# A change to a kernel

A Trainium2 kernel in raw Bass. Each change is traced through the code before it is run; then its result is given, and at the end why.

## The inputs

From the reference program:

~~~python
kernel_name = 'mk_xattn_ffn_d1_seqx_r8_5e5ba4'
~~~

The reference program's inputs, by name, type and shape:

~~~text
x: float32 [4, 256, 256]
ctx_512: float32 [4, 256, 64]
L0_xattn_Wq: float32 [64, 64]
L0_xattn_Wk: float32 [64, 64]
L0_xattn_gamma_raw: float32 []
L0_ffn_gate_w: float32 [256, 8]
L0_ffn_fc1_w: float32 [8, 256, 256]
L0_ffn_fc1_b: float32 [8, 256]
L0_ffn_fc2_w: float32 [8, 256, 256]
L0_ffn_fc2_b: float32 [8, 256]
L0_ffn_alpha: float32 [8]
~~~

## The kernel

This version passes the check below. Parts that the changes do not touch are left out, as marked.

~~~python
from contextlib import ExitStack
from math import pi
from statistics import NormalDist
import concourse.bass as bass
from concourse import mybir
P = 128
ALU = mybir.AluOpType
ACT = mybir.ActivationFunctionType
AX = mybir.AxisListType
F32 = mybir.dt.float32
F32R = mybir.dt.float32r
U32 = mybir.dt.uint32
I32 = mybir.dt.int32
TOP_K_RATIO = 0.3
HEADS = 4
LN_EPS = 1e-5
REPLACED = -3.0e38
ROUNDS = 3
GUESS_SHARE = 0.985
DAMPING = 0.9
EARLY = 2
B2_AFTER = 1
LAG = 2
def small_columns(experts, chunks):
    return [("gamma", 1), ("alpha", experts), ("gate_w", chunks * experts), ("b1", experts * chunks),
            ("identity", P), ("expert", experts), ("above", 8 * ROUNDS)]
def xattn_moe_program(nc, x, attn, small, w, b2, out):
    HID = x.shape[2]
    D = attn.shape[0]
    TOKENS = attn.shape[1] - 2 * D
    EXPERTS = w.shape[1]
    N = HID
    BATCHES = TOKENS // N
    TILES = N // P
    CH = HID // P
    STEPS = BATCHES * EXPERTS
    SIM_SCALE = 1.0 / ((D // HEADS) ** 0.5 * HEADS)
    TOP_K = max(1, int(N * TOP_K_RATIO))
    ALL_ROUNDS = (TOP_K + 7) // 8
    LAST = (TOP_K - 1) % 8
    WINDOW = 8 * ROUNDS
    MIDDLE = TOP_K - (WINDOW + 1) / 2
    Z = GUESS_SHARE * NormalDist().inv_cdf(1 - (MIDDLE + 0.5) / N)
    SIGMA = (pi / 2) ** 0.5 / N ** 2
    PER_COUNT = DAMPING * SIGMA / (N * NormalDist().pdf(Z))
    with ExitStack() as ctx:
        def sb(name, shape, dt=F32):
            return ctx.enter_context(nc.sbuf_tensor(name, shape, dt))
        def bank(name):
            return ctx.enter_context(nc.psum_tensor(name, [P, 512], F32))
        def sem(name):
            return ctx.enter_context(nc.semaphore(name))
        attn_sb = sb("attn_sb", [D, 2 * D + TOKENS])
        wq_sb, wk_sb, ctx_sb = attn_sb[:, 0:D], attn_sb[:, D:2 * D], attn_sb[:, 2 * D:]
        x_sb = sb("x_sb", [P, BATCHES, TILES, HID])
        small_sb = sb("small_sb", [P, small.shape[1]])
        cut = {}
# ... lines 58 to 63 left out
        gate_sb = cut["gate_w"].rearrange("p (c e) -> p c e", c=CH)
        b1_sb = cut["b1"].rearrange("p (e c) -> p e c", c=CH)
        w_sb = sb("w_sb", [P, EXPERTS, 2, CH, HID])
        b2_sb = sb("b2_sb", [EXPERTS, HID])
        gate_hi = sb("gate_hi", [P, CH, EXPERTS], F32R)
        gate_lo = sb("gate_lo", [P, CH, EXPERTS], F32R)
        w_hi = sb("w_hi", [P, EXPERTS, 2, CH, HID], F32R)
        w_lo = sb("w_lo", [P, EXPERTS, 2, CH, HID], F32R)
        m_sb = sb("m_sb", [D, D])
        u_sb = sb("u_sb", [D, TOKENS])
        sim = sb("sim", [P, BATCHES, TILES, N])
# ... lines 75 to 92 left out
        threshold = sb("threshold", [P, TILES])
        half = sb("half", [P, BATCHES, TILES, N])
# ... lines 95 to 101 left out
        stats2 = sb("stats2", [P, TILES, 6])
        mv2 = sb("mv2", [P, BATCHES, TILES, 2])
        veps2 = sb("veps2", [P, BATCHES, TILES])
        rstd2 = sb("rstd2", [P, BATCHES, TILES])
        neg_half = sb("neg_half", [P, TILES])
        x1 = sb("x1", [P, BATCHES, TILES, HID])
        xn = sb("xn", [P, TILES, HID])
        xt_hi = sb("xt_hi", [P, 2, CH, N], F32R)
        xt_lo = sb("xt_lo", [P, 2, CH, N], F32R)
        logits = sb("logits", [P, TILES, EXPERTS])
        best = sb("best", [P, TILES, 8])
        best_at = sb("best_at", [P, TILES, 8], U32)
        best_f = sb("best_f", [P, TILES, 2])
# ... lines 115 to 126 left out
        p_s = bank("p_s")
        p_a = bank("p_a")
        p_x = bank("p_x")
        p_g = bank("p_g")
        def tiled(b):
            return b[:, :].rearrange("p (t n) -> p t n", t=TILES)
        attn_in = sem("attn_in")
# ... lines 134 to 137 left out
        w_in = [sem(f"w_in{e}") for e in range(EXPERTS)]
        out_done = [sem(f"out_done{b}") for b in range(BATCHES)]
        m_ready = sem("m_ready")
        m_copied = sem("m_copied")
        u_ready = sem("u_ready")
        u_copied = sem("u_copied")
        sim_ready = sem("sim_ready")
        sim_copied = sem("sim_copied")
        gam_th = sem("gam_th")
        gam_ready = sem("gam_ready")
# ... lines 148 to 161 left out
        masked = sem("masked")
# ... lines 163 to 171 left out
        base_ready = sem("base_ready")
        base_sum = sem("base_sum")
        x1_ready = sem("x1_ready")
        ln2_stats = sem("ln2_stats")
        ln2_agg = sem("ln2_agg")
        ln2_veps = sem("ln2_veps")
        ln2_rstd = sem("ln2_rstd")
        xn_ready = sem("xn_ready")
        xn_t = sem("xn_t")
        xt_hi_ready = sem("xt_hi_ready")
        xt_lo_ready = sem("xt_lo_ready")
        gate_hi_ready = sem("gate_hi_ready")
        gate_lo_ready = sem("gate_lo_ready")
# ... lines 185 to 190 left out
        comb_t_ready = sem("comb_t_ready")
        b2_ready = sem("b2_ready")
        const_set = sem("const_set")
        w_hi_ready = sem("w_hi_ready")
        w_lo_ready = sem("w_lo_ready")
        w_lo_early = sem("w_lo_early")
        h_ready = sem("h_ready")
# ... lines 198 to 203 left out
        U_BANKS = (p_a, p_x, p_y[0], p_y[1])
        SIM_BANKS = ((p_s, p_h[0]), (p_h[1],) * TILES, (p_g,) * TILES, (p_s,) * TILES)
# ... lines 206 to 225 left out
        def _(pe):
            def u_of(b):
                nc.tensor.matmul(U_BANKS[b][0:D, 0:N], m_sb[:], ctx_sb[:, b * N:(b + 1) * N], start=True,
                                 stop=True).then_inc(u_ready, 1)
            def sim_of(b):
                pe.wait_ge(u_copied, b + 1)
                if b == BATCHES - 1:
                    pe.wait_ge(sim_copied, 1)
                for t in range(TILES):
                    n0 = b * N + t * P
                    nc.tensor.matmul(tiled(SIM_BANKS[b][t])[:, t, :], u_sb[:, n0:n0 + P],
                                     ctx_sb[:, b * N:(b + 1) * N], start=True, stop=True).then_inc(sim_ready, 1)
            def similarities():
                pe.wait_ge(attn_in, 16)
                nc.tensor.matmul(p_g[0:D, 0:D], wq_sb, wk_sb, start=True, stop=True).then_inc(m_ready, 1)
                pe.wait_ge(m_copied, 1)
                u_of(0)
                sim_of(0)
                pe.wait_ge(ctx_in, 16)
                for b in range(1, BATCHES):
                    u_of(b)
                for b in range(1, BATCHES):
                    sim_of(b)
            def sum_missed(b):
                pe.wait_ge(missed_ready, b + 1)
                if b == 0:
                    pe.wait_ge(u_copied, BATCHES)
                else:
                    pe.wait_ge(x1_ready, b)
                nc.tensor.matmul(p_a[0:1, 0:TILES], ones[:], missed[:], start=True, stop=True).then_inc(missed_sum, 1)
            def transpose_masked(b):
                pe.wait_ge(masked, b + 1)
                for t in range(TILES):
                    for r in range(TILES):
                        last = nc.tensor.transpose(tiled(p_a)[:, t, r * P:(r + 1) * P],
                                                   half[:, b, r, t * P:(t + 1) * P], ident_sb)
                last.then_inc(masked_t, 1)
            def transpose_xn(b):
                pe.wait_ge(xn_ready, b + 1)
                if b >= 1:
                    pe.wait_ge(xt_lo_ready, b)
                for k in range(CH):
                    for t in range(TILES):
                        last = nc.tensor.transpose(tiled(p_x)[:, k, t * P:(t + 1) * P],
                                                   xn[:, t, k * P:(k + 1) * P], ident_sb)
                last.then_inc(xn_t, 1)
            def gate(b):
                if b == 0:
                    pe.wait_ge(gate_lo_ready, 1)
                else:
                    pe.wait_ge(comb_t_ready, b)
                for t in range(TILES):
                    dst = p_g[:, t * EXPERTS:(t + 1) * EXPERTS]
                    trio = [(v, g, k) for v, g in ((xt_hi, gate_hi), (xt_hi, gate_lo), (xt_lo, gate_hi))
                            for k in range(CH)]
                    for n, (v, g, k) in enumerate(trio):
                        last = nc.tensor.matmul(dst, v[:, b % 2, k, t * P:(t + 1) * P], g[:, k, :],
                                                start=n == 0, stop=n == len(trio) - 1)
                last.then_inc(logits_ready, 1)
            def transpose_comb(b):
                pe.wait_ge(comb_ready, b + 1)
                for t in range(TILES):
                    last = nc.tensor.transpose(p_g[0:EXPERTS, 64 + t * P:64 + (t + 1) * P], comb[:, b, t, :],
                                               ident_sb)
                last.then_inc(comb_tr, 1)
            def bias_sums(b):
                pe.wait_ge(comb_t_ready, b + 1)
                if b == 0:
                    pe.wait_ge(b2_in, 16)
                else:
                    pe.wait_ge(b2_added, b)
                for t in range(TILES):
                    last = nc.tensor.matmul(tiled(p_s)[:, t, :], comb_t[:, t, :], b2_sb[:], start=True, stop=True)
                last.then_inc(b2_ready, 1)
            def up(s):
                b, e = divmod(s, EXPERTS)
                if b == 0:
                    wait_for_weights(e)
                if s >= 2:
                    pe.wait_ge(h_act_ready, s - 1)
                else:
                    pe.wait_ge(sim_copied, BATCHES * TILES)
                for c in range(CH):
                    dst = tiled(p_h[s % 2])[:, c, :]
                    trio = [(w_, v, k) for w_, v in ((w_hi, xt_hi), (w_lo, xt_hi), (w_hi, xt_lo)) for k in range(CH)]
                    for n, (w_, v, k) in enumerate(trio):
                        last = nc.tensor.matmul(dst, w_[:, e, 0, k, c * P:(c + 1) * P], v[:, b % 2, k, :],
                                                start=n == 0, stop=n == len(trio) - 1)
                last.then_inc(h_ready, 1)
            def wait_for_weights(e):
                if e < EARLY:
                    pe.wait_ge(w_lo_early, e + 1)
                else:
                    pe.wait_ge(w_lo_ready, e - EARLY + 1)
            def down(s):
                b, e = divmod(s, EXPERTS)
# ... lines 322 to 335 left out
            for s in range(STEPS + LAG):
                b, e = divmod(s, EXPERTS)
                more = b + 1 < BATCHES
                if s < STEPS:
                    if e == 0:
                        pe.wait_ge(xt_lo_ready, b + 1)
                        gate(b)
                    up(s)
                    if e == 2:
                        transpose_comb(b)
                    if e == 3:
                        bias_sums(b)
                if more and e == 3:
                    sum_missed(b + 1)
                if more and e == 5:
                    transpose_masked(b + 1)
                if more and e == 7:
                    transpose_xn(b + 1)
                if s >= LAG:
                    down(s - LAG)
        @block.scalar
        def _(act):
            def u_copy(b):
                act.wait_ge(u_ready, b + 1)
                nc.scalar.activation(u_sb[:, b * N:(b + 1) * N], U_BANKS[b][0:D, 0:N], ACT.Copy,
                                     scale=SIM_SCALE).then_inc(u_copied, 1)
            def sim_copy(b):
                for t in range(TILES):
                    act.wait_ge(sim_ready, 1 + t if b == 0 else (b + 1) * TILES)
                    nc.scalar.activation(sim[:, b, t], tiled(SIM_BANKS[b][t])[:, t, :], ACT.Copy,
                                         accum_out=row_sum[:, b, t:t + 1]).then_inc(sim_copied, 1)
            def spread_of(b):
                act.wait_ge(sim_copied, (b + 1) * TILES)
                for t in range(TILES):
                    last = nc.scalar.activation(act_waste[:, t], sim[:, b, t], ACT.Abs, scale=-float(N),
                                                bias=row_sum[:, b, t:t + 1], accum_out=spread[:, b, t:t + 1])
                last.then_inc(spread_ready, 1)
            def signs_of(b):
                act.wait_ge(guess_ready, b + 1)
                for t in range(TILES):
                    last = nc.scalar.activation(act_waste[:, t], sim[:, b, t], ACT.Sign,
                                                bias=neg_guess[:, b, t:t + 1], accum_out=signs[:, b, t:t + 1])
                last.then_inc(signs_ready, 1)
            def sigmoid(b):
                nc.scalar.activation(half[:, b], sim[:, b], ACT.Tanh, scale=0.5).then_inc(sig_th, 1)
                act.wait_ge(sig_th, b + 1)
                if b == 0:
                    act.wait_ge(gam_ready, 1)
                nc.scalar.activation(half[:, b], half[:, b], ACT.Identity, scale=gam[:, 1:2],
                                     bias=gam[:, 1:2]).then_inc(sig_ready, 1)
            def weight_hi(e):
                act.wait_ge(w_in[e], 16)
                nc.scalar.activation(w_hi[:, e], w_sb[:, e], ACT.Copy).then_inc(w_hi_ready, 1)
            def xt_hi_of(b):
                act.wait_ge(xn_t, b + 1)
                if b >= 2:
                    act.wait_ge(h_ready, (b - 1) * EXPERTS)
                nc.scalar.activation(xt_hi[:, b % 2], tiled(p_x), ACT.Copy).then_inc(xt_hi_ready, 1)
            def gelu(s):
                b, e = divmod(s, EXPERTS)
                act.wait_ge(h_ready, s + 1)
                if s >= 2:
                    act.wait_ge(h_lo_ready, s - 1)
                for c in range(CH):
                    last = nc.scalar.activation(h_act[:, s % 2, c], tiled(p_h[s % 2])[:, c, :], ACT.Gelu,
                                                bias=b1_sb[:, e, c:c + 1])
                last.then_inc(h_act_ready, 1)
            def hidden_hi(s):
                act.wait_ge(h_act_ready, s + 1)
                if s > LAG:
                    act.wait_ge(y_ready, s - LAG)
                nc.scalar.activation(h_hi[:, s % (LAG + 1)], h_act[:, s % 2], ACT.Copy).then_inc(h_hi_ready, 1)
            def comb_copy(b):
                act.wait_ge(comb_tr, b + 1)
                nc.scalar.activation(comb_t[:], p_g[0:EXPERTS, 64:64 + N].rearrange("e (t p) -> e t p", t=TILES),
                                     ACT.Copy).then_inc(comb_t_ready, 1)
            nc.scalar.preload_act_table(ACT.Gelu)
            act.wait_ge(m_ready, 1)
            nc.scalar.activation(m_sb[:], p_g[0:D, 0:D], ACT.Copy).then_inc(m_copied, 1)
            u_copy(0)
            act.wait_ge(small_in, 16)
            nc.scalar.activation(gam[:, 0:1], gamma_sb, ACT.Tanh, scale=0.5).then_inc(gam_th, 1)
            sim_copy(0)
            spread_of(0)
            for b in range(1, BATCHES):
                u_copy(b)
            signs_of(0)
            weight_hi(0)
            sigmoid(0)
            nc.scalar.activation(gate_hi[:], gate_sb, ACT.Copy).then_inc(gate_hi_ready, 1)
            for b in range(1, BATCHES):
                sim_copy(b)
            for e in range(1, EXPERTS - 2):
                weight_hi(e)
            xt_hi_of(0)
            weight_hi(EXPERTS - 2)
            weight_hi(EXPERTS - 1)
            for s in range(STEPS):
                b, e = divmod(s, EXPERTS)
                more = b + 1 < BATCHES
                gelu(s)
                hidden_hi(s)
                if e == 0:
                    act.wait_ge(gap_ready, b + 1)
                    nc.scalar.activation(gap_th[:], gap[:], ACT.Tanh, scale=0.5).then_inc(gap_th_ready, 1)
                    if more:
                        spread_of(b + 1)
                if e == 1 and more:
                    signs_of(b + 1)
                if e == 2:
                    comb_copy(b)
                if e == 3 and more:
                    sigmoid(b + 1)
                if e == 7 and more:
                    xt_hi_of(b + 1)
        @block.gpsimd
        def _(pool):
            def rstd(veps, rs, b, veps_ready, ready):
                pool.wait_ge(veps_ready, b + 1)
                nc.gpsimd.tensor_tensor(rs[:, b, :], veps[:, b, :], neg_half[:], ALU.pow).then_inc(ready, 1)
            def weight_lo(e):
                pool.wait_ge(w_hi_ready, e + 1)
                nc.gpsimd.tensor_tensor(w_lo[:, e], w_sb[:, e], w_hi[:, e], ALU.subtract).then_inc(w_lo_ready, 1)
            def base(b):
                pool.wait_ge(ln1_mul, b + 1)
                for t in range(TILES):
                    last = nc.gpsimd.tensor_scalar(x_sb[:, b, t], x_sb[:, b, t], mul1[:, b, t:t + 1],
                                                   add1[:, b, t:t + 1], ALU.mult, ALU.add)
                last.then_inc(base_ready, 1)
            def add_masked(b):
                pool.wait_ge(masked, b + 1)
                pool.wait_ge(base_ready, b + 1)
                nc.gpsimd.tensor_tensor(x_sb[:, b], x_sb[:, b], half[:, b], ALU.add).then_inc(base_sum, 1)
            def hidden_lo(s):
                pool.wait_ge(h_hi_ready, s + 1)
                if s > LAG:
                    pool.wait_ge(y_ready, s - LAG)
                nc.gpsimd.tensor_tensor(h_lo[:, s % (LAG + 1)], h_act[:, s % 2], h_hi[:, s % (LAG + 1)],
                                        ALU.subtract).then_inc(h_lo_ready, 1)
            nc.gpsimd.memset(neg_half[:], -0.5).then_inc(const_set, 1)
            nc.gpsimd.memset(ones[:], 1.0).then_inc(const_set, 1)
            pool.wait_ge(const_set, 2)
            rstd(veps1, rstd1, 0, ln1_veps, ln1_rstd)
            pool.wait_ge(gate_hi_ready, 1)
            nc.gpsimd.tensor_tensor(gate_lo[:], gate_sb, gate_hi[:], ALU.subtract).then_inc(gate_lo_ready, 1)
            base(0)
            add_masked(0)
            rstd(veps2, rstd2, 0, ln2_veps, ln2_rstd)
            for e in range(EARLY, EARLY + 2):
                weight_lo(e)
            for s in range(STEPS):
                b, e = divmod(s, EXPERTS)
                more = b + 1 < BATCHES
                if b == 0 and EARLY + 2 + e < EXPERTS:
                    weight_lo(EARLY + 2 + e)
                hidden_lo(s)
                if more and e == 1:
                    rstd(veps1, rstd1, b + 1, ln1_veps, ln1_rstd)
                if more and e == 3:
                    base(b + 1)
                if more and e == 4:
                    add_masked(b + 1)
                if more and e == 6:
                    rstd(veps2, rstd2, b + 1, ln2_veps, ln2_rstd)
        @block.vector
        def _(dve):
            def moments(rows, stats_, mv, veps, stats_ready, agg_ready, veps_ready, b):
                for t in range(TILES):
                    last = nc.vector.bn_stats(stats_[:, t, :], rows[:, b, t])
                last.then_inc(stats_ready, 1)
                dve.wait_ge(stats_ready, b + 1)
                for t in range(TILES):
                    last = nc.vector.bn_aggr(mv[:, b, t, :], stats_[:, t, :])
                last.then_inc(agg_ready, 1)
                dve.wait_ge(agg_ready, b + 1)
                nc.vector.tensor_scalar(veps[:, b, :], mv[:, b, :, 1], LN_EPS, None, ALU.add).then_inc(veps_ready, 1)
            def ln1(b):
                dve.wait_ge(x_in[min(b, 1)], 16)
                moments(x_sb, stats, mv1, veps1, ln1_stats, ln1_agg, ln1_veps, b)
            def ln1_affine(b):
                dve.wait_ge(ln1_rstd, b + 1)
                nc.vector.tensor_scalar(mul1[:, b, :], rstd1[:, b, :], gam[:, 2:3], 1.0, ALU.mult, ALU.add)
                nc.vector.scalar_tensor_tensor(add1[:, b, :], mv1[:, b, :, 0], gam[:, 3:4], rstd1[:, b, :], ALU.mult,
                                               ALU.mult).then_inc(ln1_mul, 1)
            def gamma_terms():
                dve.wait_ge(gam_th, 1)
                nc.vector.tensor_scalar(gam[:, 1:2], gam[:, 0:1], 0.125, 0.125, ALU.mult, ALU.add)
                nc.vector.tensor_scalar(gam[:, 2:3], gam[:, 0:1], -0.5, 0.5, ALU.mult, ALU.add)
                nc.vector.tensor_scalar(gam[:, 3:4], gam[:, 0:1], 0.5, -0.5, ALU.mult, ALU.add).then_inc(gam_ready, 1)
                dve.wait_ge(gam_ready, 1)
            def weight_lo(e):
                dve.wait_ge(w_hi_ready, e + 1)
                nc.vector.tensor_tensor(w_lo[:, e], w_sb[:, e], w_hi[:, e], ALU.subtract).then_inc(w_lo_early, 1)
            def first_guess(b):
                nc.vector.tensor_scalar(neg_mean[:], row_sum[:, b, :], -1.0 / N, None, ALU.mult).then_inc(mean_ready, 1)
                dve.wait_ge(mean_ready, b + 1)
                nc.vector.scalar_tensor_tensor(neg_guess[:, b, :], spread[:, b, :], -Z * SIGMA, neg_mean[:], ALU.mult,
                                               ALU.add).then_inc(guess_ready, 1)
            def better_guess(b):
                dve.wait_ge(signs_ready, b + 1)
                nc.vector.tensor_scalar(off[:], signs[:, b, :], PER_COUNT / 2, PER_COUNT * (N / 2 - MIDDLE), ALU.mult,
                                        ALU.add).then_inc(off_ready, 1)
                dve.wait_ge(off_ready, 2 * b + 1)
                nc.vector.tensor_tensor(off[:], off[:], spread[:, b, :], ALU.mult).then_inc(off_ready, 1)
                dve.wait_ge(off_ready, 2 * b + 2)
                nc.vector.tensor_tensor(guess[:], off[:], neg_guess[:, b, :], ALU.subtract).then_inc(better_ready, 1)
            def count_above(b):
                dve.wait_ge(better_ready, b + 1)
                for t in range(TILES):
                    nc.vector.tensor_scalar(above[:, t], sim[:, b, t], guess[:, t:t + 1], None, ALU.is_ge, ALU.add,
                                            accum_out=count[:, t:t + 1]).then_inc(counted, 1)
            def flag_missed(b):
                dve.wait_ge(counted, (b + 1) * TILES)
                nc.vector.tensor_scalar(few[:], count[:], TOP_K - WINDOW, None, ALU.is_lt).then_inc(few_ready, 1)
                dve.wait_ge(few_ready, b + 1)
                if b:
                    dve.wait_ge(missed_sum, b)
                nc.vector.scalar_tensor_tensor(missed[:], count[:], TOP_K, few[:], ALU.is_ge, ALU.add).then_inc(
                    missed_ready, 1)
# ... lines 555 to 565 left out
            def take_eight(r):
                for t in range(TILES):
                    tile_before()
                    step_of_tile(nc.vector.max(top[:, t, 8 * r:8 * r + 8], left[:, t]))
            def drop_eight(r):
                for t in range(TILES):
                    tile_before()
                    step_of_tile(nc.vector.match_replace(left[:, t], top[:, t, 8 * r:8 * r + 8], left[:, t], REPLACED))
            def choose(b):
                dve.wait_ge(search, steps[0])
                for t in range(TILES):
                    last = nc.vector.scalar_tensor_tensor(chosen[:, t], above_sb, count[:, t:t + 1], top[:, t, :],
                                                          ALU.is_equal, ALU.mult, accum_out=threshold[:, t:t + 1])
                last.then_inc(chosen_ready, 1)
                dve.wait_ge(chosen_ready, b + 1)
# ... lines 581 to 602 left out
            def search_again_if_missed(b):
                dve.wait_ge(missed_known, b + 1)
                rows = nc.vector.value_load(any_missed[0:1, b:b + 1].bitcast(I32))
                with nc.vector.If(rows > 0):
                    search_everything(b)
            def mask(b):
                dve.wait_ge(sig_ready, b + 1)
                for t in range(TILES):
                    last = nc.vector.scalar_tensor_tensor(half[:, b, t], sim[:, b, t], threshold[:, t:t + 1],
                                                          half[:, b, t], ALU.is_ge, ALU.mult)
                last.then_inc(masked, 1)
            def residual(b):
                dve.wait_ge(masked_t, b + 1)
                dve.wait_ge(base_sum, b + 1)
                nc.vector.tensor_tensor(x1[:, b], x_sb[:, b], tiled(p_a), ALU.add).then_inc(x1_ready, 1)
                dve.wait_ge(x1_ready, b + 1)
                moments(x1, stats2, mv2, veps2, ln2_stats, ln2_agg, ln2_veps, b)
            def normalise(b):
                dve.wait_ge(ln2_rstd, b + 1)
                if b:
                    dve.wait_ge(xn_t, b)
                for t in range(TILES):
                    last = nc.vector.tensor_scalar(xn[:, t], x1[:, b, t], mv2[:, b, t, 0:1], rstd2[:, b, t:t + 1],
                                                   ALU.subtract, ALU.mult)
                last.then_inc(xn_ready, 1)
            def xt_lo_of(b):
                dve.wait_ge(xt_hi_ready, b + 1)
                nc.vector.tensor_tensor(xt_lo[:, b % 2], tiled(p_x), xt_hi[:, b % 2], ALU.subtract).then_inc(
                    xt_lo_ready, 1)
            gated = [0]
            def step(ins):
                gated[0] += 1
                ins.then_inc(gating, 1)
            def settle():
                dve.wait_ge(gating, gated[0])
            def top2(b):
                dve.wait_ge(logits_ready, b + 1)
                step(nc.vector.tensor_copy(logits[:], p_g[:, 0:TILES * EXPERTS].rearrange("p (t e) -> p t e", t=TILES)))
                settle()
                for t in range(TILES):
                    step(nc.vector.max(best[:, t], logits[:, t]))
                settle()
                nc.vector.tensor_tensor(gap[:], best[:, :, 0], best[:, :, 1], ALU.subtract).then_inc(gap_ready, 1)
                for t in range(TILES):
                    step(nc.vector.max_index(best_at[:, t], best[:, t], logits[:, t]))
                settle()
                step(nc.vector.tensor_copy(best_f[:], best_at[:, :, 0:2]))
# ... lines 650 to 665 left out
            def add_biases(b):
                dve.wait_ge(b2_ready, b + 1)
                dve.wait_ge(y_added, b * EXPERTS + B2_AFTER + 1)
                nc.vector.tensor_tensor(acc[:, b % 2], acc[:, b % 2], tiled(p_s), ALU.add).then_inc(b2_added, 1)
# ... lines 670 to 683 left out
            ln1(0)
            gamma_terms()
            ln1_affine(0)
            dve.wait_ge(spread_ready, 1)
            first_guess(0)
            better_guess(0)
            count_above(0)
            flag_missed(0)
            drop_above(0)
# ... lines 693 to 698 left out
            choose(0)
            search_again_if_missed(0)
            mask(0)
            weight_lo(0)
            residual(0)
            weight_lo(1)
            normalise(0)
            xt_lo_of(0)
            for s in range(STEPS + LAG):
                b, e = divmod(s, EXPERTS)
                nxt = b + 1
                if b < BATCHES and e == 0:
                    top2(b)
                    combine(b)
                if b < BATCHES and e == B2_AFTER + LAG + 1:
                    add_biases(b)
                if nxt < BATCHES:
                    if e == 1:
                        dve.wait_ge(spread_ready, nxt + 1)
                        first_guess(nxt)
                        ln1(nxt)
                    if e == 2:
                        better_guess(nxt)
                        count_above(nxt)
                        flag_missed(nxt)
                        drop_above(nxt)
                    if e == 3:
                        take_eight(0)
                        drop_eight(0)
                        take_eight(1)
                        ln1_affine(nxt)
                    if e == 4:
                        know_missed(nxt)
                        drop_eight(1)
                        take_eight(2)
                        choose(nxt)
                        search_again_if_missed(nxt)
                        mask(nxt)
                    if e == 6:
                        residual(nxt)
                    if e == 7:
                        normalise(nxt)
                        xt_lo_of(nxt)
                if s >= LAG:
                    add_expert(s - LAG)
def kernel(x, ctx_512, L0_xattn_Wq, L0_xattn_Wk, L0_xattn_gamma_raw, L0_ffn_gate_w, L0_ffn_fc1_w, L0_ffn_fc1_b,
# ... lines 745 to 748 left out
    B, S, H = x.shape
    T = B * S // P
    E = L0_ffn_fc1_w.shape[0]
    C = H // P
# ... lines 753 to 756 left out
    parts = {
        "gamma": repeated(L0_xattn_gamma_raw),
        "alpha": repeated(L0_ffn_alpha),
        "gate_w": np.asarray(L0_ffn_gate_w).reshape(C, P, E).transpose(1, 0, 2).reshape(P, -1),
        "b1": np.asarray(L0_ffn_fc1_b).reshape(E, C, P).transpose(2, 0, 1).reshape(P, -1),
        "identity": np.eye(P, dtype=np.float32),
# ... lines 763 to 775 left out
    aps = {k: nc.dram_tensor(k, v.shape, mybir.dt.from_np(v.dtype), kind="ExternalInput").ap()
           for k, v in arrays.items()}
    out = nc.dram_tensor("out", (P, T, H), F32, kind="ExternalOutput").ap()
# ... lines 779 to 782 left out
~~~

## The check

Each version is built for the chip and then run in the instruction-level simulator with its race detector on. The run must end, and the outputs must be finite and agree with the reference within bounds. A version can fail by a data race, a semaphore race, a deadlock, NaN or inf, wrong values, a read of memory that it has not written, or a refusal by the build. The simulator fills memory that was never written with NaN and refuses most reads of bytes that still belong to an earlier tile.

## Change 1, to the kernel above

~~~diff
--- before.py
+++ after.py
@@ -1,6 +1,5 @@
 from contextlib import ExitStack
-from math import pi
-from statistics import NormalDist
+from math import erf, exp, pi
 import concourse.bass as bass
 from concourse import mybir
 P = 128
@@ -18,9 +17,20 @@
 ROUNDS = 3
 GUESS_SHARE = 0.985
 DAMPING = 0.9
-EARLY = 2
-B2_AFTER = 1
+EARLY = 1
+B2_AFTER = 2
 LAG = 2
+def normal_density(z):
+    return exp(-z * z / 2) / (2 * pi) ** 0.5
+def normal_quantile(share):
+    low, high = -8.0, 8.0
+    for _ in range(60):
+        middle = (low + high) / 2
+        if (1 + erf(middle / 2 ** 0.5)) / 2 < share:
+            low = middle
+        else:
+            high = middle
+    return low
 def small_columns(experts, chunks):
     return [("gamma", 1), ("alpha", experts), ("gate_w", chunks * experts), ("b1", experts * chunks),
             ("identity", P), ("expert", experts), ("above", 8 * ROUNDS)]
@@ -40,9 +50,9 @@
     LAST = (TOP_K - 1) % 8
     WINDOW = 8 * ROUNDS
     MIDDLE = TOP_K - (WINDOW + 1) / 2
-    Z = GUESS_SHARE * NormalDist().inv_cdf(1 - (MIDDLE + 0.5) / N)
+    Z = GUESS_SHARE * normal_quantile(1 - (MIDDLE + 0.5) / N)
     SIGMA = (pi / 2) ** 0.5 / N ** 2
-    PER_COUNT = DAMPING * SIGMA / (N * NormalDist().pdf(Z))
+    PER_COUNT = DAMPING * SIGMA / (N * normal_density(Z))
     with ExitStack() as ctx:
         def sb(name, shape, dt=F32):
             return ctx.enter_context(nc.sbuf_tensor(name, shape, dt))
@@ -65,8 +75,7 @@
         b1_sb = cut["b1"].rearrange("p (e c) -> p e c", c=CH)
         w_sb = sb("w_sb", [P, EXPERTS, 2, CH, HID])
         b2_sb = sb("b2_sb", [EXPERTS, HID])
-        gate_hi = sb("gate_hi", [P, CH, EXPERTS], F32R)
-        gate_lo = sb("gate_lo", [P, CH, EXPERTS], F32R)
+        gate_parts = sb("gate_parts", [P, CH, 2, EXPERTS], F32R)
         w_hi = sb("w_hi", [P, EXPERTS, 2, CH, HID], F32R)
         w_lo = sb("w_lo", [P, EXPERTS, 2, CH, HID], F32R)
         m_sb = sb("m_sb", [D, D])
@@ -108,6 +117,7 @@
         xn = sb("xn", [P, TILES, HID])
         xt_hi = sb("xt_hi", [P, 2, CH, N], F32R)
         xt_lo = sb("xt_lo", [P, 2, CH, N], F32R)
+        logits_lo = sb("logits_lo", [P, TILES, EXPERTS])
         logits = sb("logits", [P, TILES, EXPERTS])
         best = sb("best", [P, TILES, 8])
         best_at = sb("best_at", [P, TILES, 8], U32)
@@ -127,6 +137,7 @@
         p_s = bank("p_s")
         p_a = bank("p_a")
         p_x = bank("p_x")
+        XT_BANKS = (p_x, p_a)
         p_g = bank("p_g")
         def tiled(b):
             return b[:, :].rearrange("p (t n) -> p t n", t=TILES)
@@ -141,6 +152,7 @@
         m_copied = sem("m_copied")
         u_ready = sem("u_ready")
         u_copied = sem("u_copied")
+        u_rest_copied = sem("u_rest_copied")
         sim_ready = sem("sim_ready")
         sim_copied = sem("sim_copied")
         gam_th = sem("gam_th")
@@ -191,6 +203,7 @@
         comb_t_ready = sem("comb_t_ready")
         b2_ready = sem("b2_ready")
         const_set = sem("const_set")
+        w_hi_early = sem("w_hi_early")
         w_hi_ready = sem("w_hi_ready")
         w_lo_ready = sem("w_lo_ready")
         w_lo_early = sem("w_lo_early")
@@ -228,7 +241,7 @@
                 nc.tensor.matmul(U_BANKS[b][0:D, 0:N], m_sb[:], ctx_sb[:, b * N:(b + 1) * N], start=True,
                                  stop=True).then_inc(u_ready, 1)
             def sim_of(b):
-                pe.wait_ge(u_copied, b + 1)
+                pe.wait_ge(u_rest_copied, b) if b else pe.wait_ge(u_copied, 1)
                 if b == BATCHES - 1:
                     pe.wait_ge(sim_copied, 1)
                 for t in range(TILES):
@@ -249,38 +262,39 @@
             def sum_missed(b):
                 pe.wait_ge(missed_ready, b + 1)
                 if b == 0:
-                    pe.wait_ge(u_copied, BATCHES)
+                    pe.wait_ge(u_copied, 1)
                 else:
-                    pe.wait_ge(x1_ready, b)
+                    pe.wait_ge(xt_lo_ready, b * CH)
                 nc.tensor.matmul(p_a[0:1, 0:TILES], ones[:], missed[:], start=True, stop=True).then_inc(missed_sum, 1)
             def transpose_masked(b):
-                pe.wait_ge(masked, b + 1)
-                for t in range(TILES):
-                    for r in range(TILES):
+                for r in range(TILES):
+                    pe.wait_ge(masked, b * TILES + r + 1)
+                    for t in range(TILES):
                         last = nc.tensor.transpose(tiled(p_a)[:, t, r * P:(r + 1) * P],
                                                    half[:, b, r, t * P:(t + 1) * P], ident_sb)
                 last.then_inc(masked_t, 1)
             def transpose_xn(b):
-                pe.wait_ge(xn_ready, b + 1)
-                if b >= 1:
-                    pe.wait_ge(xt_lo_ready, b)
-                for k in range(CH):
-                    for t in range(TILES):
-                        last = nc.tensor.transpose(tiled(p_x)[:, k, t * P:(t + 1) * P],
+                pe.wait_ge(x1_ready, (b + 1) * TILES)
+                if b:
+                    pe.wait_ge(xt_lo_ready, b * CH)
+                for t in range(TILES):
+                    pe.wait_ge(xn_ready, b * TILES + t + 1)
+                    for k in range(CH):
+                        last = nc.tensor.transpose(XT_BANKS[k][:, t * P:(t + 1) * P],
                                                    xn[:, t, k * P:(k + 1) * P], ident_sb)
-                last.then_inc(xn_t, 1)
+                        if t == TILES - 1:
+                            last.then_inc(xn_t, 1)
             def gate(b):
                 if b == 0:
                     pe.wait_ge(gate_lo_ready, 1)
                 else:
                     pe.wait_ge(comb_t_ready, b)
                 for t in range(TILES):
-                    dst = p_g[:, t * EXPERTS:(t + 1) * EXPERTS]
-                    trio = [(v, g, k) for v, g in ((xt_hi, gate_hi), (xt_hi, gate_lo), (xt_lo, gate_hi))
-                            for k in range(CH)]
-                    for n, (v, g, k) in enumerate(trio):
-                        last = nc.tensor.matmul(dst, v[:, b % 2, k, t * P:(t + 1) * P], g[:, k, :],
-                                                start=n == 0, stop=n == len(trio) - 1)
+                    for n, (v, k) in enumerate((v, k) for v in (xt_hi, xt_lo) for k in range(CH)):
+                        last = nc.tensor.matmul(p_g[:, t * 2 * EXPERTS:(t + 1) * 2 * EXPERTS],
+                                                v[:, b % 2, k, t * P:(t + 1) * P],
+                                                gate_parts[:, k].rearrange("p j e -> p (j e)"),
+                                                start=n == 0, stop=n == 2 * CH - 1)
                 last.then_inc(logits_ready, 1)
             def transpose_comb(b):
                 pe.wait_ge(comb_ready, b + 1)
@@ -301,14 +315,18 @@
                 b, e = divmod(s, EXPERTS)
                 if b == 0:
                     wait_for_weights(e)
+                if e == 0:
+                    pe.wait_ge(xt_hi_ready, (b + 1) * CH)
                 if s >= 2:
                     pe.wait_ge(h_act_ready, s - 1)
                 else:
                     pe.wait_ge(sim_copied, BATCHES * TILES)
+                trio = [(w_, v, k) for w_, v in ((w_hi, xt_hi), (w_lo, xt_hi), (w_hi, xt_lo)) for k in range(CH)]
                 for c in range(CH):
                     dst = tiled(p_h[s % 2])[:, c, :]
-                    trio = [(w_, v, k) for w_, v in ((w_hi, xt_hi), (w_lo, xt_hi), (w_hi, xt_lo)) for k in range(CH)]
                     for n, (w_, v, k) in enumerate(trio):
+                        if e == 0 and c == 0 and v is xt_lo:
+                            pe.wait_ge(xt_lo_ready, b * CH + k + 1)
                         last = nc.tensor.matmul(dst, w_[:, e, 0, k, c * P:(c + 1) * P], v[:, b % 2, k, :],
                                                 start=n == 0, stop=n == len(trio) - 1)
                 last.then_inc(h_ready, 1)
@@ -336,21 +354,20 @@
             for s in range(STEPS + LAG):
                 b, e = divmod(s, EXPERTS)
                 more = b + 1 < BATCHES
-                if s < STEPS:
-                    if e == 0:
-                        pe.wait_ge(xt_lo_ready, b + 1)
-                        gate(b)
-                    up(s)
-                    if e == 2:
-                        transpose_comb(b)
-                    if e == 3:
-                        bias_sums(b)
-                if more and e == 3:
-                    sum_missed(b + 1)
-                if more and e == 5:
-                    transpose_masked(b + 1)
                 if more and e == 7:
                     transpose_xn(b + 1)
+                if s < STEPS:
+                    up(s)
+                    if e == 0:
+                        gate(b)
+                    if e == 3:
+                        transpose_comb(b)
+                    if e == 4:
+                        bias_sums(b)
+                if more and e == 2:
+                    sum_missed(b + 1)
+                if more and e == 4:
+                    transpose_masked(b + 1)
                 if s >= LAG:
                     down(s - LAG)
         @block.scalar
@@ -387,10 +404,11 @@
                 act.wait_ge(w_in[e], 16)
                 nc.scalar.activation(w_hi[:, e], w_sb[:, e], ACT.Copy).then_inc(w_hi_ready, 1)
             def xt_hi_of(b):
-                act.wait_ge(xn_t, b + 1)
                 if b >= 2:
                     act.wait_ge(h_ready, (b - 1) * EXPERTS)
-                nc.scalar.activation(xt_hi[:, b % 2], tiled(p_x), ACT.Copy).then_inc(xt_hi_ready, 1)
+                for k in range(CH):
+                    act.wait_ge(xn_t, b * CH + k + 1)
+                    nc.scalar.activation(xt_hi[:, b % 2, k], XT_BANKS[k][:, 0:N], ACT.Copy).then_inc(xt_hi_ready, 1)
             def gelu(s):
                 b, e = divmod(s, EXPERTS)
                 act.wait_ge(h_ready, s + 1)
@@ -417,44 +435,45 @@
             nc.scalar.activation(gam[:, 0:1], gamma_sb, ACT.Tanh, scale=0.5).then_inc(gam_th, 1)
             sim_copy(0)
             spread_of(0)
-            for b in range(1, BATCHES):
-                u_copy(b)
             signs_of(0)
-            weight_hi(0)
+            weight_hi(EARLY)
             sigmoid(0)
-            nc.scalar.activation(gate_hi[:], gate_sb, ACT.Copy).then_inc(gate_hi_ready, 1)
+            weight_hi(EARLY + 1)
+            nc.scalar.activation(gate_parts[:, :, 0], gate_sb, ACT.Copy).then_inc(gate_hi_ready, 1)
             for b in range(1, BATCHES):
                 sim_copy(b)
-            for e in range(1, EXPERTS - 2):
+                weight_hi(EARLY + 1 + b)
+            weight_hi(EARLY + BATCHES + 1)
+            xt_hi_of(0)
+            for e in range(EARLY + BATCHES + 2, EXPERTS):
                 weight_hi(e)
-            xt_hi_of(0)
-            weight_hi(EXPERTS - 2)
-            weight_hi(EXPERTS - 1)
             for s in range(STEPS):
                 b, e = divmod(s, EXPERTS)
                 more = b + 1 < BATCHES
+                if e == 7 and more:
+                    xt_hi_of(b + 1)
                 gelu(s)
-                hidden_hi(s)
                 if e == 0:
                     act.wait_ge(gap_ready, b + 1)
                     nc.scalar.activation(gap_th[:], gap[:], ACT.Tanh, scale=0.5).then_inc(gap_th_ready, 1)
-                    if more:
-                        spread_of(b + 1)
-                if e == 1 and more:
+                hidden_hi(s)
+                if b == 0 and e == 0:
+                    spread_of(1)
+                if e == 0 and more:
                     signs_of(b + 1)
-                if e == 2:
+                if e == 2 and more:
+                    sigmoid(b + 1)
+                if e == 3:
                     comb_copy(b)
-                if e == 3 and more:
-                    sigmoid(b + 1)
-                if e == 7 and more:
-                    xt_hi_of(b + 1)
+                if e == 6 and b + 2 < BATCHES:
+                    spread_of(b + 2)
         @block.gpsimd
         def _(pool):
             def rstd(veps, rs, b, veps_ready, ready):
                 pool.wait_ge(veps_ready, b + 1)
                 nc.gpsimd.tensor_tensor(rs[:, b, :], veps[:, b, :], neg_half[:], ALU.pow).then_inc(ready, 1)
             def weight_lo(e):
-                pool.wait_ge(w_hi_ready, e + 1)
+                pool.wait_ge(w_hi_ready, e - EARLY + 1)
                 nc.gpsimd.tensor_tensor(w_lo[:, e], w_sb[:, e], w_hi[:, e], ALU.subtract).then_inc(w_lo_ready, 1)
             def base(b):
                 pool.wait_ge(ln1_mul, b + 1)
@@ -463,7 +482,7 @@
                                                    add1[:, b, t:t + 1], ALU.mult, ALU.add)
                 last.then_inc(base_ready, 1)
             def add_masked(b):
-                pool.wait_ge(masked, b + 1)
+                pool.wait_ge(masked, (b + 1) * TILES)
                 pool.wait_ge(base_ready, b + 1)
                 nc.gpsimd.tensor_tensor(x_sb[:, b], x_sb[:, b], half[:, b], ALU.add).then_inc(base_sum, 1)
             def hidden_lo(s):
@@ -476,38 +495,40 @@
             nc.gpsimd.memset(ones[:], 1.0).then_inc(const_set, 1)
             pool.wait_ge(const_set, 2)
             rstd(veps1, rstd1, 0, ln1_veps, ln1_rstd)
+            base(0)
+            for e in range(EARLY, EARLY + 3):
+                weight_lo(e)
             pool.wait_ge(gate_hi_ready, 1)
-            nc.gpsimd.tensor_tensor(gate_lo[:], gate_sb, gate_hi[:], ALU.subtract).then_inc(gate_lo_ready, 1)
-            base(0)
-            add_masked(0)
+            nc.gpsimd.tensor_tensor(gate_parts[:, :, 1], gate_sb, gate_parts[:, :, 0], ALU.subtract).then_inc(
+                gate_lo_ready, 1)
             rstd(veps2, rstd2, 0, ln2_veps, ln2_rstd)
-            for e in range(EARLY, EARLY + 2):
+            for e in range(EARLY + 3, EARLY + 5):
                 weight_lo(e)
             for s in range(STEPS):
                 b, e = divmod(s, EXPERTS)
                 more = b + 1 < BATCHES
-                if b == 0 and EARLY + 2 + e < EXPERTS:
-                    weight_lo(EARLY + 2 + e)
                 hidden_lo(s)
+                if b == 0 and e in (1, 3):
+                    weight_lo(EARLY + 5 + e // 2)
                 if more and e == 1:
                     rstd(veps1, rstd1, b + 1, ln1_veps, ln1_rstd)
+                if more and e == 2:
+                    base(b + 1)
                 if more and e == 3:
-                    base(b + 1)
-                if more and e == 4:
                     add_masked(b + 1)
-                if more and e == 6:
+                if more and e == 5:
                     rstd(veps2, rstd2, b + 1, ln2_veps, ln2_rstd)
         @block.vector
         def _(dve):
-            def moments(rows, stats_, mv, veps, stats_ready, agg_ready, veps_ready, b):
-                for t in range(TILES):
-                    last = nc.vector.bn_stats(stats_[:, t, :], rows[:, b, t])
-                last.then_inc(stats_ready, 1)
-                dve.wait_ge(stats_ready, b + 1)
-                for t in range(TILES):
-                    last = nc.vector.bn_aggr(mv[:, b, t, :], stats_[:, t, :])
-                last.then_inc(agg_ready, 1)
-                dve.wait_ge(agg_ready, b + 1)
+            def moments(rows, stats_, mv, veps, stats_ready, agg_ready, veps_ready, b, rows_ready=None):
+                for t in range(TILES):
+                    if rows_ready is not None:
+                        dve.wait_ge(rows_ready, b * TILES + t + 1)
+                    nc.vector.bn_stats(stats_[:, t, :], rows[:, b, t]).then_inc(stats_ready, 1)
+                for t in range(TILES):
+                    dve.wait_ge(stats_ready, b * TILES + t + 1)
+                    nc.vector.bn_aggr(mv[:, b, t, :], stats_[:, t, :]).then_inc(agg_ready, 1)
+                dve.wait_ge(agg_ready, (b + 1) * TILES)
                 nc.vector.tensor_scalar(veps[:, b, :], mv[:, b, :, 1], LN_EPS, None, ALU.add).then_inc(veps_ready, 1)
             def ln1(b):
                 dve.wait_ge(x_in[min(b, 1)], 16)
@@ -523,9 +544,15 @@
                 nc.vector.tensor_scalar(gam[:, 2:3], gam[:, 0:1], -0.5, 0.5, ALU.mult, ALU.add)
                 nc.vector.tensor_scalar(gam[:, 3:4], gam[:, 0:1], 0.5, -0.5, ALU.mult, ALU.add).then_inc(gam_ready, 1)
                 dve.wait_ge(gam_ready, 1)
-            def weight_lo(e):
-                dve.wait_ge(w_hi_ready, e + 1)
+            def weight_parts(e):
+                dve.wait_ge(w_in[e], 16)
+                nc.vector.tensor_copy(w_hi[:, e], w_sb[:, e]).then_inc(w_hi_early, 1)
+                dve.wait_ge(w_hi_early, e + 1)
                 nc.vector.tensor_tensor(w_lo[:, e], w_sb[:, e], w_hi[:, e], ALU.subtract).then_inc(w_lo_early, 1)
+            def u_copy(b):
+                dve.wait_ge(u_ready, b + 1)
+                nc.vector.tensor_scalar(u_sb[:, b * N:(b + 1) * N], U_BANKS[b][0:D, 0:N], SIM_SCALE, None,
+                                        ALU.mult).then_inc(u_rest_copied, 1)
             def first_guess(b):
                 nc.vector.tensor_scalar(neg_mean[:], row_sum[:, b, :], -1.0 / N, None, ALU.mult).then_inc(mean_ready, 1)
                 dve.wait_ge(mean_ready, b + 1)
@@ -608,27 +635,31 @@
             def mask(b):
                 dve.wait_ge(sig_ready, b + 1)
                 for t in range(TILES):
-                    last = nc.vector.scalar_tensor_tensor(half[:, b, t], sim[:, b, t], threshold[:, t:t + 1],
-                                                          half[:, b, t], ALU.is_ge, ALU.mult)
-                last.then_inc(masked, 1)
+                    nc.vector.scalar_tensor_tensor(half[:, b, t], sim[:, b, t], threshold[:, t:t + 1],
+                                                   half[:, b, t], ALU.is_ge, ALU.mult).then_inc(masked, 1)
+            def add_masked(b):
+                dve.wait_ge(base_ready, b + 1)
+                dve.wait_ge(masked, (b + 1) * TILES)
+                nc.vector.tensor_tensor(x_sb[:, b], x_sb[:, b], half[:, b], ALU.add).then_inc(base_sum, 1)
             def residual(b):
                 dve.wait_ge(masked_t, b + 1)
                 dve.wait_ge(base_sum, b + 1)
-                nc.vector.tensor_tensor(x1[:, b], x_sb[:, b], tiled(p_a), ALU.add).then_inc(x1_ready, 1)
-                dve.wait_ge(x1_ready, b + 1)
-                moments(x1, stats2, mv2, veps2, ln2_stats, ln2_agg, ln2_veps, b)
+                for t in range(TILES):
+                    nc.vector.tensor_tensor(x1[:, b, t], x_sb[:, b, t], tiled(p_a)[:, t, :], ALU.add).then_inc(
+                        x1_ready, 1)
+                moments(x1, stats2, mv2, veps2, ln2_stats, ln2_agg, ln2_veps, b, x1_ready)
             def normalise(b):
                 dve.wait_ge(ln2_rstd, b + 1)
                 if b:
-                    dve.wait_ge(xn_t, b)
-                for t in range(TILES):
-                    last = nc.vector.tensor_scalar(xn[:, t], x1[:, b, t], mv2[:, b, t, 0:1], rstd2[:, b, t:t + 1],
-                                                   ALU.subtract, ALU.mult)
-                last.then_inc(xn_ready, 1)
+                    dve.wait_ge(xn_t, b * CH)
+                for t in range(TILES):
+                    nc.vector.tensor_scalar(xn[:, t], x1[:, b, t], mv2[:, b, t, 0:1], rstd2[:, b, t:t + 1],
+                                            ALU.subtract, ALU.mult).then_inc(xn_ready, 1)
             def xt_lo_of(b):
-                dve.wait_ge(xt_hi_ready, b + 1)
-                nc.vector.tensor_tensor(xt_lo[:, b % 2], tiled(p_x), xt_hi[:, b % 2], ALU.subtract).then_inc(
-                    xt_lo_ready, 1)
+                for k in range(CH):
+                    dve.wait_ge(xt_hi_ready, b * CH + k + 1)
+                    nc.vector.tensor_tensor(xt_lo[:, b % 2, k], XT_BANKS[k][:, 0:N], xt_hi[:, b % 2, k],
+                                            ALU.subtract).then_inc(xt_lo_ready, 1)
             gated = [0]
             def step(ins):
                 gated[0] += 1
@@ -637,7 +668,10 @@
                 dve.wait_ge(gating, gated[0])
             def top2(b):
                 dve.wait_ge(logits_ready, b + 1)
-                step(nc.vector.tensor_copy(logits[:], p_g[:, 0:TILES * EXPERTS].rearrange("p (t e) -> p t e", t=TILES)))
+                parts = p_g[:, 0:TILES * 2 * EXPERTS].rearrange("p (t j e) -> p t j e", t=TILES, j=2)
+                step(nc.vector.tensor_copy(logits_lo[:], parts[:, :, 1]))
+                settle()
+                step(nc.vector.tensor_tensor(logits[:], parts[:, :, 0], logits_lo[:], ALU.add))
                 settle()
                 for t in range(TILES):
                     step(nc.vector.max(best[:, t], logits[:, t]))
@@ -684,8 +718,13 @@
             ln1(0)
             gamma_terms()
             ln1_affine(0)
+            for e in range(EARLY):
+                weight_parts(e)
+            u_copy(1)
             dve.wait_ge(spread_ready, 1)
             first_guess(0)
+            for b in range(2, BATCHES):
+                u_copy(b)
             better_guess(0)
             count_above(0)
             flag_missed(0)
@@ -699,45 +738,48 @@
             choose(0)
             search_again_if_missed(0)
             mask(0)
-            weight_lo(0)
+            add_masked(0)
             residual(0)
-            weight_lo(1)
             normalise(0)
             xt_lo_of(0)
             for s in range(STEPS + LAG):
                 b, e = divmod(s, EXPERTS)
                 nxt = b + 1
-                if b < BATCHES and e == 0:
-                    top2(b)
-                    combine(b)
-                if b < BATCHES and e == B2_AFTER + LAG + 1:
-                    add_biases(b)
                 if nxt < BATCHES:
-                    if e == 1:
+                    if e == 0:
                         dve.wait_ge(spread_ready, nxt + 1)
                         first_guess(nxt)
                         ln1(nxt)
-                    if e == 2:
+                if b < BATCHES:
+                    if e == 0:
+                        top2(b)
+                    if e == 1:
+                        combine(b)
+                    if e == B2_AFTER + LAG + 2:
+                        add_biases(b)
+                if nxt < BATCHES:
+                    if e == 1:
                         better_guess(nxt)
                         count_above(nxt)
                         flag_missed(nxt)
+                    if e == 2:
                         drop_above(nxt)
-                    if e == 3:
                         take_eight(0)
                         drop_eight(0)
+                        ln1_affine(nxt)
+                    if e == 3:
                         take_eight(1)
-                        ln1_affine(nxt)
-                    if e == 4:
                         know_missed(nxt)
                         drop_eight(1)
                         take_eight(2)
                         choose(nxt)
                         search_again_if_missed(nxt)
                         mask(nxt)
+                    if e == 5:
+                        residual(nxt)
                     if e == 6:
-                        residual(nxt)
+                        normalise(nxt)
                     if e == 7:
-                        normalise(nxt)
                         xt_lo_of(nxt)
                 if s >= LAG:
                     add_expert(s - LAG)
~~~

### Trace

**1. Hunks, in order.**
- Imports and constants: `NormalDist` is replaced by `normal_density` and `normal_quantile`; EARLY goes 2→1 and B2_AFTER 1→2.
- Buffers: `gate_parts` replaces `gate_hi`/`gate_lo`, `logits_lo` is new, and `XT_BANKS = (p_x, p_a)`. New semaphores are `u_rest_copied` and `w_hi_early`.
- PE: new waits in `sim_of`, `sum_missed`, `transpose_masked` and `transpose_xn`; `gate` writes 2·EXPERTS columns per tile; `up` waits per chunk; the main loop is reordered.
- Scalar: `xt_hi_of` works per chunk, `u_copy(1..)` is gone, weights are reordered, and `spread_of`, `signs_of`, `sigmoid`, `comb_copy` move.
- Pool: `weight_lo` indices shift, `add_masked(0)` is gone, loop steps move.
- Vector: `moments`, `mask`, `residual`, `normalise` and `xt_lo_of` signal per tile or chunk; `weight_parts`, `u_copy` and `add_masked` are new; `top2` adds two halves; the main loop is reordered.

**2. Sizes.** `U_BANKS` has four entries, so BATCHES is taken as 4. The steps at `e == 7` point to 8 experts. `p_h` and the other banks hold 512 fp32 as `TILES` × N, so N = 256, TILES = CH = 2 are the natural values. The constants from `normal_quantile` are a 60-step bisection on [-8, 8], which gives the same Z to rounding. SBUF grows by one small `logits_lo` tile, so no space sum is needed.

**3. Weights.** Does each expert get both parts, with counts that match? The scalar queue issues `weight_hi` for 1, 2, then 3, 4, 5 with the sims, then 6, then 7. Expert 0 is `weight_parts(0)` on the vector engine. Pool's `weight_lo` covers 1-3, 4-5, then 6 at e = 1 and 7 at e = 3. Its wait `w_hi_ready, e - EARLY + 1` is 1 for expert 1 and 7 for expert 7. PE's `w_lo_ready, e - EARLY + 1` matches that. Every count agrees.

**4. u copies and banks.** Batch 0 is still copied by the scalar engine into `u_copied`; batches 1-3 are copied by the vector engine into `u_rest_copied`. `sim_of(b)` waits `u_rest_copied, b`, so sim 3 needs 3 copies. `sum_missed(0)` waits `u_copied, 1`, and `p_a` is `U_BANKS[0]`, so the bank's only earlier reader is covered. Each vector `u_copy` reads a single PSUM tensor, which the Trainium skill allows (at most one PSUM tensor input per VectorE instruction).

**5. `p_a` as second transpose bank.** Could `transpose_xn` overwrite masked sums still being read? `pe.wait_ge(x1_ready, (b + 1) * TILES)` requires both residual reads of `p_a`. The next `sum_missed` waits `xt_lo_ready, b * CH`, after the last vector read of the bank. Ordered both ways.

**6. Gate halves.** `gate_parts[:, :, 0]` is written by the scalar engine; pool waits `gate_hi_ready`, writes half 1, and PE waits `gate_lo_ready`. `top2` first copies the low half to SBUF, settles, then adds a PSUM half to the SBUF half, so only one input lies in PSUM. `gate` runs after `up` at e = 0, whose per-chunk waits reach `xt_lo_ready` 2 for batch 0, so `xt_lo` is present.

**7. Prologue of the vector queue.** `u_copy(1)` waits `u_ready` 2, from PE's `u_of(1)` after `ctx_in`. `dve.wait_ge(spread_ready, 1)` is met by scalar `spread_of(0)`. `signs_of(0)` needs `guess_ready` 1, which `first_guess(0)` gives. `add_masked(0)` on the vector engine waits `base_ready` 1; pool reaches `base(0)` after `rstd(veps1, ...)`, which needs only `ln1_veps`. `residual(0)` waits for PE's `masked_t`, which follows two `masked` counts. `normalise(0)` needs pool's `ln2_rstd`; before it pool does weights 1-3 and `gate_lo`, all fed by the part of the scalar prologue ahead of `xt_hi_of(0)`, which waits for nothing later. `xt_lo_of(0)` gets `xt_hi_ready` from `xt_hi_of(0)`. The prologue completes.

**8. Step s = 0, vector queue.** Here b = 0, e = 0, nxt = 1. The first new lines are
`if e == 0: dve.wait_ge(spread_ready, nxt + 1)`, a wait for 2, then `first_guess(1)`, `ln1(1)`, and only afterwards `if e == 0: top2(b)`. Who brings `spread_ready` to 2? Each `spread_of` adds one, on its last activation. The prologue runs only `spread_of(0)`; the rewritten loop `for b in range(1, BATCHES)` there holds `sim_copy(b)` and `weight_hi(EARLY + 1 + b)`, no spread. The second increment must come from `spread_of(1)` inside the scalar loop.

**9. Step s = 0, scalar queue.** The order is `gelu(0)`, then `if e == 0: act.wait_ge(gap_ready, b + 1)`, the tanh, `hidden_hi(0)`, and only then `if b == 0 and e == 0: spread_of(1)`. So `spread_of(1)` stands behind `gap_ready` ≥ 1. `gap_ready` is incremented in `top2`, at the `gap` subtraction. `top2(0)` is the first call of it, and it stands behind the vector wait of step 8.

**10. Is the cycle closed?** Vector waits for `spread_ready` 2; scalar can give it only after `gap_ready` 1; that comes only after the vector wait. The Trainium skill states that each engine has its own instruction stream and synchronises only by semaphores, and that these two queues are strict FIFO, so neither passes its wait. The old order avoided this: `top2(b)` at e = 0 came first and the spread wait was at e = 1. In later batches the spread is issued at `e == 6` one batch earlier, so only batch 0 is caught. The left-out parts of `combine` and `add_expert` belong to later vector calls; the scalar block is printed whole, and it holds no other `spread_of`.

**11. Remaining places.** `base_sum` is raised by the vector engine for batch 0 and by pool later; pool's first waits for `masked` 4, issued after vector's wait for 1, so it is ordered. `xt_hi` slot reuse at b ≥ 2 waits `h_ready, (b - 1) * EXPERTS`, after `gate(b - 2)` on PE. B2_AFTER moves with `add_biases`; the parts of `down` and `add_expert` that are left out are not judged.

**12. Weighing.** No race or illegal operand was found ahead of the main loop. The wait cycle at s = 0 is met on every schedule, before any output can be written. The forecast is that vector and scalar queues stop for ever, with PE and pool stalling behind them.

Verdict before the run: it deadlocks (chance of passing: 3 in 100).

### Result

The version deadlocked.

~~~text
DeadlockException: Deadlock detected!
simulate(): machine quiescent with 36 timeline(s) still parked — deadlock:
  core 0 I-1172: parked on SemWait { wait: SyncWait { sync_type: semaphore, id: 169, ant_name: Some("gap_ready"), wait_mode: sem_ge_imm, wait_value: Some(1), wait_reg: None }, receive_overhead_ns: 8 }
  core 0 I-1469: parked on SemWait { wait: SyncWait { sync_type: semaphore, id: 182, ant_name: Some("h_hi_ready"), wait_mode: sem_ge_imm, wait_value: Some(1), wait_reg: None }, receive_overhead_ns: 35 }
[cut]
~~~

## Trying a fix

Steps 8 to 10 found it. The parked wait for `gap_ready` at 1 is the scalar wait of step 9; `h_hi_ready` at 1 is pool's `hidden_lo(0)`, behind the same stop. `spread_of(1)` must precede the gap wait; placed after `gelu(0)`, it stays ordered behind `signs_of(0)`.

~~~diff
--- before.py
+++ after.py
@@ -454,10 +454,10 @@
                     xt_hi_of(b + 1)
                 gelu(s)
+                if b == 0 and e == 0:
+                    spread_of(1)
                 if e == 0:
                     act.wait_ge(gap_ready, b + 1)
                     nc.scalar.activation(gap_th[:], gap[:], ACT.Tanh, scale=0.5).then_inc(gap_th_ready, 1)
                 hidden_hi(s)
-                if b == 0 and e == 0:
-                    spread_of(1)
                 if e == 0 and more:
                     signs_of(b + 1)
~~~

`spread_of(1)` now needs only `sim_copied` 4, reached in the scalar prologue, so `spread_ready` 2 arrives and `top2(0)` can run. Counts are unchanged. Reuse of `act_waste` follows `signs_of(0)` through `signs_ready`, vector, PE and `h_ready`. Later batches' waits trace through without a cycle. What remains is a hidden race in the reordered loops or in the left-out parts of `down`, `combine` and `add_expert`; a pass is likelier than not. Chance of passing: 83 in 100.

The patched version deadlocked.

~~~text
DeadlockException: Deadlock detected!
simulate(): machine quiescent with 17 timeline(s) still parked — deadlock:
  Core 0: DVE waits for an instruction of its own.
  The program has branches, so an instruction said to be still to come may never run.
  Core 0: DVE is stuck at I-1988 (TensorScalarPtr, kernel.py:715): b2_added (Sem150) is 0 and must be >= 1. DVE I-1992 (TensorTensor, kernel.py:703) would add 1, but comes 3 instructions after this wait, on the same engine; 3 more instructions would add to it.
  Core 0: SP is stuck at I-67 (DMACopy, kernel.py:235): y_added (Sem185) is 3
~~~

### A second try, on top of the first

The run shows the first fault gone: DVE has passed batch 0's spread wait and now shows one that it hid. DVE, on its own line of the message, waits for `b2_added` at 1, while its own later instruction would raise it. SP's line gives `y_added` as 3, so experts 0, 1 and 2 are added. `add_expert(3)` runs at s = 3 + `LAG` = 5, and it likely holds the wait in a left-out line, as expert `B2_AFTER + 1`. The change calls `add_biases` at `e == B2_AFTER + LAG + 2`, which is 6, a step too late; before, 1 + 2 + 1 = 4 stood ahead of `add_expert(2)`. The repair must put the bias sum between experts 2 and 3: `+ 1` gives 5, ahead of `add_expert(3)`. Changing `B2_AFTER` would move both together.

~~~diff
--- before.py
+++ after.py
@@ -756,5 +756,5 @@
                     if e == 1:
                         combine(b)
-                    if e == B2_AFTER + LAG + 2:
+                    if e == B2_AFTER + LAG + 1:
                         add_biases(b)
                 if nxt < BATCHES:
~~~

At s = 5 `add_biases(0)` finds `y_added` 3 from `add_expert(2)` at s = 4, and `b2_ready` 1 comes from PE's `bias_sums(0)` at s = 4, after the scalar `comb_copy(0)` at s = 3; neither waits for vector's step 5. `b2_added` then precedes `add_expert(3)`, in every batch. The left-out output and `down` waits could still hide a race in later batches, yet the traced order of the loops holds, so a pass is likely. Chance of passing: 87 in 100.

The patched version passed the check.

The pass confirms the two moves together, not on a chip. The patch cures both faults; it gives up `spread_of(1)`'s place behind `hidden_hi(0)` and the extra step before `add_biases`. "Must precede the gap wait" is too strong: `top2(0)` ahead of the `spread_ready` wait would also break the cycle. "Needs only `sim_copied` 4" omits `gelu(0)`'s `h_ready` wait. The first try's "Later batches' waits trace through without a cycle" was wrong as well: the step of `add_biases` depends on e alone, so the second fault lay in batch 0 and would have come again in every later batch. The wait inside `add_expert` rests on left-out lines.

## Why change 1 failed

The deciding rule is from the Trainium skill: these queues are strict FIFO and meet only through semaphores. Before the change, `top2(b)` was issued at e = 0 and the `spread_ready` wait stood at e = 1, so a `spread_of(b + 1)` behind the scalar gap wait was harmless.

The second fault falls under the same rule within one queue: an engine that waits for an increment of its own must have issued that increment earlier. `add_biases` therefore has to stand ahead of the `add_expert` call that waits for it, likely by a left-out line. Before the change both fell in the same step, with `add_biases` first, since `add_expert(s - LAG)` closes the loop body.

A chip would hang too (not run).

The trace in hindsight. The forecast was right, for the real cause. Steps 8 to 10 decided it.

Step 2 inferred the shapes (TILES = CH = 2, 8 experts); the cycle does not depend on them. Step 7 passed over the unprinted placement of `sum_missed(0)`; the scalar wait on `gap_ready` shows that the scalar prologue and `gelu(0)`'s waits were passed.

Step 11 left `down` and `add_expert` unjudged, and its remark that B2_AFTER moves with `add_biases` missed that the call moved by two steps (e = 4 to e = 6) while B2_AFTER rose by one. The run of the first try shows that this mismatch alone deadlocks once the first cycle is gone.

The patched version keeps the other parts of the change that steps 3 to 6 closed, and they passed in the simulator; that settles nothing about a chip.

To carry over. When a change moves a wait earlier on one engine's queue, or an increment later, find the instruction that raises the semaphore to that count and list the waits standing before it on its own queue, for the first batch separately from later ones.
